# Rework of the output tail: last chunk's scale moved to the Vector engine through a shared helper, and ScalarE gating and normalising split into two loops

A Trainium2 kernel in raw Bass, reviewed for correctness before it was run.

## The reference

~~~python
import numpy as np
import jax
import jax.numpy as jnp
def _softmax(x, axis=-1):
    return jax.nn.softmax(x, axis=axis)
def _gelu(x):
    return jax.nn.gelu(x, approximate=True)
def _silu(x):
    return jax.nn.silu(x)
def _sigmoid(x):
    return jax.nn.sigmoid(x)
def _layernorm(x, axis=-1, eps=1e-05):
    m = jnp.mean(x, axis=axis, keepdims=True)
    v = jnp.var(x, axis=axis, keepdims=True)
    return (x - m) / jnp.sqrt(v + eps)
def _scatter_add(tgt, idx, src, axis=0):
    return tgt.at[idx].add(src)
def _segment_sum(src, seg, n):
    return jax.ops.segment_sum(src, seg, n)
kernel_name = 'mk_adaln_d1_jaxref_r8_f5c877'
def setup_inputs(seed: int=0):
    np.random.seed(seed)
    _w = jnp.asarray
    def _L0_attn_setup():
        import jax, jax.numpy as jnp
        import numpy as np
        B, T, C = (4, 256, 128)
        H, D = (16, 64)
        MAX_REL = 16
        NUM_BUCKETS = 2 * MAX_REL + 1
        key = jax.random.key(seed)
        ks = jax.random.split(key, 7)
        x = jax.random.normal(ks[0], (B, T, C), dtype=jnp.float32)
        Wq = jax.random.normal(ks[1], (H, C, D), dtype=jnp.float32) * 0.02
        Wk = jax.random.normal(ks[2], (H, C, D), dtype=jnp.float32) * 0.02
        Wv = jax.random.normal(ks[3], (H, C, D), dtype=jnp.float32) * 0.02
        Wp = jax.random.normal(ks[4], (H * D, C), dtype=jnp.float32) * 0.02
        bp = jnp.zeros((C,), dtype=jnp.float32)
        rel_table = jax.random.normal(ks[5], (NUM_BUCKETS, H), dtype=jnp.float32) * 0.02
        return {'x': x, 'Wq': Wq, 'Wk': Wk, 'Wv': Wv, 'Wp': Wp, 'bp': bp, 'rel_table': rel_table}
    _L0_attn_in = _L0_attn_setup()
    def _L0_ffn_setup():
        import math
        import jax, jax.numpy as jnp
        import numpy as np
        E = 8
        TOPK = 2
        CF = 1.25
        EPS = 1e-05
        NEG = -1e+30
        def _layer_norm(x, gamma, beta):
            mu = jnp.mean(x, axis=-1, keepdims=True)
            var = jnp.mean((x - mu) ** 2, axis=-1, keepdims=True)
            return (x - mu) * jax.lax.rsqrt(var + EPS) * gamma + beta
        key = jax.random.key(seed)
        ks = jax.random.split(key, 8)
        B, S, H, F = (4, 256, 128, 512)
        hidden_states = jax.random.normal(ks[0], (B, S, H), jnp.float32)
        token_mask = jnp.ones((B, S), jnp.int32)
        Wr = jax.random.normal(ks[1], (H, E), jnp.float32) * 0.001
        br = jnp.zeros((E,), jnp.float32)
        W1 = jax.random.normal(ks[2], (E, H, F), jnp.float32) * (1.0 / np.sqrt(H))
        b1 = jax.random.normal(ks[3], (E, F), jnp.float32) * 0.01
        W2 = jax.random.normal(ks[4], (E, F, H), jnp.float32) * (1.0 / np.sqrt(F))
        b2 = jax.random.normal(ks[5], (E, H), jnp.float32) * 0.01
        gamma = jnp.ones((H,), jnp.float32)
        beta = jnp.zeros((H,), jnp.float32)
        return {'hidden_states': hidden_states, 'Wr': Wr, 'br': br, 'W1': W1, 'b1': b1, 'W2': W2, 'b2': b2, 'gamma': gamma, 'beta': beta, 'token_mask': token_mask}
    _L0_ffn_in = _L0_ffn_setup()
    _L0_c = _w((lambda *s: np.random.randn(*s).astype(np.float32) * 0.05)(8, 128))
    _L0_wmod = _w((lambda *s: np.random.randn(*s).astype(np.float32) * 0.05)(128, 6 * 128) * 128 ** (-0.5))
    _d = {'L0_attn_x': _L0_attn_in['x'], 'L0_attn_Wq': _L0_attn_in['Wq'], 'L0_attn_Wk': _L0_attn_in['Wk'], 'L0_attn_Wv': _L0_attn_in['Wv'], 'L0_attn_Wp': _L0_attn_in['Wp'], 'L0_attn_bp': _L0_attn_in['bp'], 'L0_attn_rel_table': _L0_attn_in['rel_table'], 'L0_ffn_Wr': _L0_ffn_in['Wr'], 'L0_ffn_br': _L0_ffn_in['br'], 'L0_ffn_W1': _L0_ffn_in['W1'], 'L0_ffn_b1': _L0_ffn_in['b1'], 'L0_ffn_W2': _L0_ffn_in['W2'], 'L0_ffn_b2': _L0_ffn_in['b2'], 'L0_ffn_gamma': _L0_ffn_in['gamma'], 'L0_ffn_beta': _L0_ffn_in['beta'], 'L0_ffn_token_mask': _L0_ffn_in['token_mask'], 'L0_c': _L0_c, 'L0_wmod': _L0_wmod}
    _x0 = _d['L0_attn_x']
    _d['L0_attn_x'] = jax.random.normal(jax.random.fold_in(jax.random.key(seed), 1), (8, 256, 128), dtype=_x0.dtype)
    del _x0
    return _d
def reference(L0_attn_x, L0_attn_Wq, L0_attn_Wk, L0_attn_Wv, L0_attn_Wp, L0_attn_bp, L0_attn_rel_table, L0_ffn_Wr, L0_ffn_br, L0_ffn_W1, L0_ffn_b1, L0_ffn_W2, L0_ffn_b2, L0_ffn_gamma, L0_ffn_beta, L0_ffn_token_mask, L0_c, L0_wmod):
    def _L0_attn_ref(x, Wq, Wk, Wv, Wp, bp, rel_table):
        import jax, jax.numpy as jnp
        import numpy as np
        B, T, C = (4, 256, 128)
        H, D = (16, 64)
        MAX_REL = 16
        NUM_BUCKETS = 2 * MAX_REL + 1
        Tq = x.shape[1]
        pos = jnp.arange(Tq)
        rel = pos[None, :] - pos[:, None]
        idx = jnp.clip(rel + MAX_REL, 0, NUM_BUCKETS - 1)
        bias = rel_table[idx]
        bias = jnp.transpose(bias, (2, 0, 1))
        q = jnp.einsum('btc,hcd->bhtd', x, Wq)
        k = jnp.einsum('btc,hcd->bhtd', x, Wk)
        v = jnp.einsum('btc,hcd->bhtd', x, Wv)
        scale = 1.0 / jnp.sqrt(jnp.float32(D))
        scores = jnp.einsum('bhtd,bhsd->bhts', q, k) * scale + bias[None]
        causal = jnp.tril(jnp.ones((Tq, Tq), dtype=bool))
        scores = jnp.where(causal[None, None], scores, jnp.float32(-jnp.inf))
        w = jax.nn.softmax(scores, axis=-1)
        out = jnp.einsum('bhts,bhsd->bhtd', w, v)
        out = jnp.transpose(out, (0, 2, 1, 3)).reshape(x.shape[0], Tq, H * D)
        return out @ Wp + bp
    def _L0_ffn_ref(hidden_states, Wr, br, W1, b1, W2, b2, gamma, beta, token_mask):
        import math
        import jax, jax.numpy as jnp
        import numpy as np
        E = 8
        TOPK = 2
        CF = 1.25
        EPS = 1e-05
        NEG = -1e+30
        def _layer_norm(x, gamma, beta):
            mu = jnp.mean(x, axis=-1, keepdims=True)
            var = jnp.mean((x - mu) ** 2, axis=-1, keepdims=True)
            return (x - mu) * jax.lax.rsqrt(var + EPS) * gamma + beta
        B, S, H = hidden_states.shape
        x = hidden_states.reshape(-1, H)
        N = x.shape[0]
        logits = x @ Wr + br
        top_vals, top_idx = jax.lax.top_k(logits, TOPK)
        w = jax.nn.softmax(top_vals, axis=-1)
        flat_idx = top_idx.reshape(-1)
        flat_tok = jnp.repeat(jnp.arange(N), TOPK)
        w_flat = w.reshape(-1)
        cap = max(int(math.ceil(N / E * CF)), 1)
        key_mat = jnp.where(flat_idx[None, :] == jnp.arange(E)[:, None], w_flat[None, :], NEG)
        kv, ki = jax.lax.top_k(key_mat, cap)
        valid = kv > NEG / 2
        tok = flat_tok[ki]
        gate = jnp.where(valid, w_flat[ki], 0.0)
        xe = x[tok]
        h1 = jnp.einsum('ech,ehf->ecf', xe, W1) + b1[:, None, :]
        h1 = jax.nn.gelu(h1, approximate=False)
        y = jnp.einsum('ecf,efh->ech', h1, W2) + b2[:, None, :]
        out = jnp.zeros_like(x).at[tok.reshape(-1)].add((y * gate[..., None]).reshape(-1, H))
        out = out.reshape(B, S, H) + hidden_states
        return _layer_norm(out, gamma, beta)
    x = L0_attn_x
    mod = (_silu(L0_c) @ L0_wmod).reshape(L0_c.shape[0], 6, 1, -1)
    sa, ca, ga, sb, cb, gb = (mod[:, 0], mod[:, 1], mod[:, 2], mod[:, 3], mod[:, 4], mod[:, 5])
    ga = (2 * (ga >= 0) - 1) * jnp.maximum(jnp.abs(ga), 0.25)
    gb = (2 * (gb >= 0) - 1) * jnp.maximum(jnp.abs(gb), 0.25)
    h = _layernorm(x, axis=-1) * (1 + ca) + sa
    x = x + ga * _L0_attn_ref(h, L0_attn_Wq, L0_attn_Wk, L0_attn_Wv, L0_attn_Wp, L0_attn_bp, L0_attn_rel_table)
    h = _layernorm(x, axis=-1) * (1 + cb) + sb
    x = x + gb * _L0_ffn_ref(h, L0_ffn_Wr, L0_ffn_br, L0_ffn_W1, L0_ffn_b1, L0_ffn_W2, L0_ffn_b2, L0_ffn_gamma, L0_ffn_beta, L0_ffn_token_mask)
    return x
_drawn_inputs = setup_inputs
def setup_inputs(seed=0):
    import zlib
    import numpy as np
    out = dict(_drawn_inputs(seed))
    spreads = {'L0_attn_bp': (0.0, 0.311),
     'L0_ffn_br': (0.0, 0.1),
     'L0_ffn_gamma': (1.0, 0.2),
     'L0_ffn_beta': (0.0, 0.31)}
    factors = {'L0_attn_Wq': 8.0,
     'L0_attn_Wk': 8.0,
     'L0_attn_Wv': 8.0,
     'L0_attn_Wp': 8.0,
     'L0_attn_rel_table': 8.0,
     'L0_ffn_b1': 64.0,
     'L0_ffn_b2': 64.0}
    for name, (base, spread) in spreads.items():
        noise = np.random.default_rng([zlib.crc32(name.encode()), seed]).standard_normal(out[name].shape)
        drawn = base * np.exp(spread * noise) if base else spread * noise
        out[name] = jnp.asarray(drawn.astype(out[name].dtype))
    for name, factor in factors.items():
        out[name] = (out[name] * factor).astype(out[name].dtype)
    return out
~~~

## The kernel before

This version passed the check below.

Parts that the change does not touch are left out, as marked.

~~~python
import concourse.bass as bass
from concourse import mybir
from contextlib import ExitStack
def adaln_attention_moe_kernel(nc, x, Wq, Wk, Wv, Wp, bp, rel_table, Wr, br, W1, b1, W2, b2,
                               gamma, beta, c, wmod, out):
    f32 = mybir.dt.float32
    f32r = mybir.dt.float32r
    bf16 = mybir.dt.bfloat16
    i32 = mybir.dt.int32
    ALU = mybir.AluOpType
    ACT = mybir.ActivationFunctionType
    X = mybir.AxisListType.X
    B, T, C = x.shape
    H, _, D = Wq.shape
    E, _, F = W1.shape
    P = 128
    REL = 16
    NT = B * T // P
    TPB = T // P
    assert (T, C, D, H, TPB) == (256, P, 64, 16, 2)
    CAP = -(-B * T * 5 // (4 * E))
    SLOTS = E * CAP
    TRASH = SLOTS
    NOWHERE = 2 * B * T
    SLOT_TILES = SLOTS // P
    PAIR = 2 * CAP // P
    HALF = CAP % P
    assert 2 * CAP == PAIR * P and 2 * HALF == P
    HG = 4
    NHG = H // HG
    GROUPS = B * NHG
    UNROLL = 2 * NHG
    FT = F // P
    EPS = 1e-5
    NEG = -1e30
    SCALE = float(D) ** -0.5
    BAND = P + T - 1
    BITS = 30
    DIGIT = 3
    ROUNDS = BITS // DIGIT
    CANDS = 2 ** DIGIT - 1
    ROUND_UNROLL = 5
    MODS = 6
    OUT_CHUNKS = 4
    SA, CA, GA, SB, CB, GB = range(MODS)
    ctx = ExitStack()
    with ctx:
        def sb(name, shape, dt=f32, within=ctx):
            return within.enter_context(nc.sbuf_tensor(name, shape, dt))
        def sem(name):
            return ctx.enter_context(nc.semaphore(name))
        mod_dram = nc.dram_tensor("mod_dram", [B, MODS * C], f32, kind="Internal").ap()
        band_dram = nc.dram_tensor("band_dram", [H, BAND], f32, kind="Internal").ap()
        h2_dram = nc.dram_tensor("h2_dram", [B * T, C], f32, kind="Internal").ap()
        ye_dram = nc.dram_tensor("ye_dram", [B * T * 2, C], f32, kind="Internal").ap()
# ... lines 56 to 70 left out
        NEWTON = 3
# ... lines 72 to 97 left out
        HI, LO = 0, 1
# ... lines 99 to 138 left out
        w2_sb = sb("w2_sb", [P, E, FT, C])
        y_got = sb("y_got", [P, NT, 2, C])
        lane_is = sb("lane_is", [P, 2, NT, P], bf16)
        tile_is = sb("tile_is", [P, 2, NT, SLOT_TILES])
# ... lines 143 to 146 left out
        y_sb = sb("y_sb", [P, E // 2, PAIR, C])
        ggb = sb("ggb", [P, B, C])
        xgb = sb("xgb", [P, NT, C])
        out_sb = sb("out_sb", [P, NT, C])
        banks = ctx.enter_context(nc.psum_tensor("banks", [P, 8, 512], f32))
        KU, SP_, TP, OB, AUX, HT0 = (0, 1), (2, 3), (4, 5), 6, 7, 2
# ... lines 153 to 180 left out
        ln2_pool, ln2_dve = sem("ln2_pool"), sem("ln2_dve")
        attn_made, x2_made, norm2_made, h2_kept = (
            sem("attn_made"), sem("x2_made"), sem("norm2_made"), sem("h2_kept"))
        pool_chain = sem("pool_chain")
        top_made, e1_made = sem("top_made"), sem("e1_made")
        search_chain, compared, count_ready = sem("search_chain"), sem("compared"), sem("count_ready")
        masks_made, prefix_ready = sem("masks_made"), sem("prefix_ready")
        sel_made, pos_ready = sem("sel_made"), sem("pos_ready")
        ld_xe = [sem(f"ld_xe{q}") for q in range(E // 2)]
        st_h2, y_sent = sem("st_h2"), sem("y_sent")
        tiles_known, val_made, lanes_made = sem("tiles_known"), sem("val_made"), sem("lanes_made")
        held_ready, token_made, row_made = sem("held_ready"), sem("token_made"), sem("row_made")
        ld_y = [sem(f"ld_y{s}") for s in range(OUT_CHUNKS)]
        ggb_made, gates_made, fin_gated, fin_main, fin_chain, fin_stats, fin_norm, fin_scaled = (
            sem(n) for n in ("ggb_made", "gates_made", "fin_gated", "fin_main", "fin_chain", "fin_stats",
                             "fin_norm", "fin_scaled"))
        x_ready, x_copied = sem("x_ready"), sem("x_copied")
        f_ready, gelu_done = sem("f_ready"), sem("gelu_done")
        y_ready, y_copied = sem("y_ready"), sem("y_copied")
        out_made, st_out = sem("out_made"), sem("st_out")
        block = ctx.enter_context(nc.Block())
        def both(ap):
            return ap.unsqueeze(1).to_broadcast([P, TPB, C])
        LAG_S, LAG_T, LAG_U, LAG_O = 2, 3, 4, 5
        TRANSPOSES, G_IN_STEP = (0, 1, 2, 3, 8, 9), ((), (8, 9), (10, 11, 12), (13,))
        CONSTS = 9 + CANDS
        W_BANK = (4, 5, 6, 7, 4, 5, 6, 7, 4, 5, 6, 4, 5, 6)
        STEPS = GROUPS + 2 * NHG + 1
        def each_slot_tile(ap):
            return ap.unsqueeze(3).to_broadcast([P, 2, NT, SLOT_TILES])
        def y_tiles(e):
            whole, mid = PAIR // 2, PAIR // 2
            if e % 2 == 0:
                return [(t, 0, P) for t in range(whole)] + [(mid, 0, HALF)]
            return [(mid, HALF, P)] + [(t, 0, P) for t in range(mid + 1, PAIR)]
        def flip(ap):
            return ap.rearrange("p (t n) -> p t n", n=P)[:, :, ::-1]
        def heads_of(q):
            k = (q - 4) if q < 8 else (q - 10)
            return slice(k % 2 + 8 * (k // 2), k % 2 + 8 * (k // 2) + 7, 2)
        class Links:
            def __init__(self, eng, chain, base=0, alone=False):
                self.eng, self.chain, self.count, self.alone = eng, chain, base, alone
            def __call__(self, ins):
                self.count = self.count + 1
                ins.then_inc(self.chain, 1)
                self.eng.wait_ge(self.chain, reached(self.eng, self.count) if self.alone else self.count)
        wait_register = {}
        def reached(eng, value):
            if not isinstance(value, int):
                if eng not in wait_register:
                    wait_register[eng] = eng.alloc_register("reached")
                eng.reg_mov(wait_register[eng], value)
                value = wait_register[eng]
            eng.wait_ge(id_made, 1)
            return value
        def pT_part(r, a, k):
            part = pT1[:, r, a, :, :] if k == 2 else pT0[:, r, a, 2 * k:2 * k + 2, :]
            return part.rearrange("p h t -> p (h t)")
        def w_at(at):
            return at // NHG
        def has(at, lag):
            return 0 <= at - lag < GROUPS
        def attention(eng, step):
            for m in range(UNROLL):
                step(m, m, m // NHG)
            with eng.Fori(1, GROUPS // UNROLL) as i:
                for j in range(UNROLL):
                    step(UNROLL * i + j, UNROLL + j, 2 * i + j // NHG)
# ... lines 250 to 252 left out
        def _(sp):
# ... lines 254 to 279 left out
            sp.dma_start(ye_dram.rearrange("(p a) n -> p a n", p=P),
                         zeros[:, :].unsqueeze(1).to_broadcast([P, 2 * NT, C])).then_inc(zero_st, 16)
            sp.wait_ge(h2_kept, B)
            sp.dma_start(h2_dram.rearrange("(t p) n -> p t n", p=P), hn[:, 0:NT, :]).then_inc(st_h2, 16)
            sp.wait_ge(lg_copied, B + 1)
            sp.dma_start(w1_sb[:, :, :], W1.rearrange("e c f -> c e f")).then_inc(ld_w1, 16)
            sp.dma_start(w2_sb[:, :, :, :], W2.rearrange("e (f p) c -> p e f c", p=P)).then_inc(ld_w2, 16)
            sp.wait_ge(y_sent, 16 * PAIR * E // 2)
            n = NT // OUT_CHUNKS
            by_token = ye_dram.rearrange("(t p k) n -> p t k n", p=P, k=2)
            for s in range(OUT_CHUNKS):
                sp.dma_start(y_got[:, n * s:n * (s + 1), :, :], by_token[:, n * s:n * (s + 1), :, :]
                             ).then_inc(ld_y[s], 16)
            for s in range(OUT_CHUNKS):
                sp.wait_ge(out_made, s + 1)
                sp.dma_start(out.rearrange("b (t p) n -> p (b t) n", p=P)[:, n * s:n * (s + 1), :],
                             out_sb[:, n * s:n * (s + 1), :]).then_inc(st_out, 16)
            sp.wait_ge(st_out, 16 * OUT_CHUNKS)
        @block.gpsimd
        def _(pool):
            nc.gpsimd.memset(ident[:, :], 0.0).then_inc(id_set, 1)
            nc.gpsimd.memset(ones_bf[:, :], 1.0).then_inc(const_made, 1)
            pool.wait_ge(id_set, 1)
            nc.gpsimd.affine_select(out=ident[:, :], in_=ident[:, :], compare_op=ALU.not_equal,
                                    fill=1.0, base=0, pattern=[[-1, P]], channel_multiplier=1
                                    ).then_inc(id_made, 1)
            nc.gpsimd.memset(zeros[:, :], 0.0).then_inc(zero_set, 1)
            nc.gpsimd.memset(h2_cur[:, :, :], 0.0).then_inc(h2_made, 1)
            pool.wait_ge(const_made, 1)
            nc.gpsimd.affine_select(out=before_bf[:, :], in_=ones_bf[:, :], compare_op=ALU.is_gt,
                                    fill=0.0, base=0, pattern=[[1, P]], channel_multiplier=-1
# ... lines 311 to 325 left out
            nc.gpsimd.memset(cand[:, 0, :], 0).then_inc(const_made, 1)
            t_, s_ = nc.gpsimd.tensor_tensor, nc.gpsimd.tensor_scalar
            def input_of(b):
                links = Links(pool, hn_chain, 4 * (b - 1))
                hb, xb = hn[:, 2 * b:2 * b + TPB, :], xr[:, 2 * b:2 * b + TPB, :]
                def each(ap):
                    return ap[:, 2 * b:2 * b + TPB].unsqueeze(2).to_broadcast([P, TPB, C])
                links(t_(hb, xb, each(mv[:, :, 0]), op=ALU.subtract))
                links(t_(hb, hb, each(rstd[:, :]), op=ALU.mult))
                links(t_(hb, hb, both(mod[:, b, CA, :]), op=ALU.mult))
                links(t_(hb, hb, both(mod[:, b, SA, :]), op=ALU.add))
            def step(m, at, w):
                if at == 0:
                    pool.wait_ge(stats_made, 1)
                    pool.wait_ge(ld_mod0, 16)
                if at == 1:
                    pool.wait_ge(ld_modr, 16)
                b = w - 2
                late = w_at(at) >= 2
                links = Links(pool, ln2_pool, LN2_POOL_LINKS * b, alone=True)
                def mods(k):
                    return mod[:, bass.ds(b, 1), k, :].to_broadcast([P, TPB, C])
                if at % NHG == 2 and late:
                    xb = xr[:, bass.ds(2 * b, TPB), :]
                    pool.wait_ge(attn_made, reached(pool, b + 1))
                    links(t_(gtmp[:, 1, :, :], gtmp[:, 0, :, :], mods(GA), op=ALU.mult))
                    t_(xb, xb, gtmp[:, 1, :, :], op=ALU.add).then_inc(x2_made, 1)
                if has(at, LAG_S):
                    n, r = m - LAG_S, at % 2
                    for k, (lo, hi) in enumerate(((0, P), (P, P + T))):
                        pool.wait_ge(inv_made, reached(pool, 2 * n + k + 1))
                        part = S2[:, r, :, lo:hi]
                        t_(part, part, rowinv[:, r, HG * k:HG * k + HG].unsqueeze(2)
                           .to_broadcast([P, HG, hi - lo]), op=ALU.mult).then_inc(normed, 1)
                if at % NHG == 0 and has(at, 0):
                    pool.wait_ge(hT_copied, reached(pool, w + 1))
                    if w_at(at) >= 2:
                        pool.wait_ge(s_ready, reached(pool, 3 * (m - 5) + 3))
                    for k in (HI, LO):
                        nc.gpsimd.tensor_copy(hTq[:, w_at(at) % 2, k, :].rearrange("p (t n) -> p t n", n=P),
# ... lines 366 to 368 left out
                if at == B - 1:
                    nc.gpsimd.memset(hn[:, NT:, :], 0.0).then_inc(hn_chain, 4)
                if at % NHG == 3 and late:
                    links.count = LN2_POOL_LINKS * b + 1
                    pool.wait_ge(h2T_ready, reached(pool, w - 1))
                    pool.wait_ge(norm2_made, reached(pool, b + 1))
                    links(t_(gtmp[:, 1, :, :], gtmp[:, 0, :, :], mods(CB), op=ALU.mult))
                    t_(h2_cur[:, :, :], gtmp[:, 1, :, :], mods(SB), op=ALU.add).then_inc(h2_made, 1)
                    pool.wait_ge(h2_made, reached(pool, b + 2))
                    nc.gpsimd.tensor_copy(hn[:, bass.ds(2 * b, TPB), :], h2_cur[:, :, :]).then_inc(h2_kept, 1)
            attention(pool, step)
            pool.wait_ge(ld_small, 16 * 6)
            def per_batch(ap):
                return ap.unsqueeze(1).to_broadcast([P, B, C])
            t_(ggb[:, :, :], mod[:, :, GB, :], per_batch(gamma_bc[:, :]), op=ALU.mult).then_inc(ggb_made, 1)
            t_(out_sb[:, 0:B, :], mod[:, :, GB, :], per_batch(beta_bc[:, :]), op=ALU.mult).then_inc(ggb_made, 1)
            pool.wait_ge(ggb_made, 2)
            t_(xgb[:, :, :].rearrange("p (b t) n -> p b t n", t=TPB),
               xr[:, :, :].rearrange("p (b t) n -> p b t n", t=TPB),
               out_sb[:, 0:B, :].unsqueeze(2).to_broadcast([P, B, TPB, C]), op=ALU.add).then_inc(ggb_made, 1)
            pool.wait_ge(tiles_known, 1)
            for a in range(2):
                t_(tile_val[:, :, :, a, :], tile_is[:, :, :, :], each_slot_tile(digit[:, a, :, :]), op=ALU.mult
                   ).then_inc(val_made, 1)
            pool.wait_ge(st_h2, 16)
            pool.wait_ge(token_made, 1)
            for q in range(E // 2):
                for t in range(PAIR):
                    nc.gpsimd.indirect_dma_start(
                        out=xe_sb[:, q, t, :], out_offset=None, in_=h2_dram,
                        in_offset=bass.IndirectOffsetOnAxis(ap=token_of[:, 1, PAIR * q + t:PAIR * q + t + 1], axis=0),
                        bounds_check=B * T - 1, oob_is_err=False).then_inc(ld_xe[q], 16)
            pool.wait_ge(row_made, 1)
            pool.wait_ge(zero_st, 16)
            for q in range(E // 2):
                for t in range(PAIR):
                    pool.wait_ge(y_copied, 4 * q + (1, 1, 3, 4, 4)[t])
                    nc.gpsimd.indirect_dma_start(
                        out=ye_dram, out_offset=bass.IndirectOffsetOnAxis(
                            ap=row_of[:, PAIR * q + t:PAIR * q + t + 1], axis=0),
                        in_=y_sb[:, q, t, :], in_offset=None, bounds_check=NOWHERE - 1, oob_is_err=False
                    ).then_inc(y_sent, 16)
            n = NT // OUT_CHUNKS
            for s in range(OUT_CHUNKS):
                part = hn[:, n * s:n * (s + 1), :].rearrange("p (b t) n -> p b t n", t=TPB)
                bs = slice(n * s // TPB, n * (s + 1) // TPB)
                pool.wait_ge(fin_norm, n * (s + 1))
                t_(part, part, ggb[:, bs, :].unsqueeze(2).to_broadcast([P, n // TPB, TPB, C]), op=ALU.mult
                   ).then_inc(fin_scaled, 1)
                if s < OUT_CHUNKS - 1:
                    pool.wait_ge(fin_scaled, s + 1)
                    tiles = slice(n * s, n * (s + 1))
                    t_(out_sb[:, tiles, :], hn[:, tiles, :], xgb[:, tiles, :], op=ALU.add).then_inc(out_made, 1)
        @block.scalar
        def _(act):
            act.dma_start(xr[:, 0:TPB, :], x[0].rearrange("(t p) n -> p t n", p=P)).then_inc(ld_x0, 16)
            act.dma_start(tabT[:, :], rel_table.rearrange("r h -> h r"), allow_slow_non_contiguous=True).then_inc(ld_tab, 16)
            act.dma_start(bp_bc[:, :], bp.partition_broadcast(P)).then_inc(ld_tab, 16)
            act.wait_ge(ld_c, 16)
            nc.scalar.activation(silu[:, 0, :], cT[:, :], ACT.Exp, scale=-1.0).then_inc(silu_exp, 1)
            def weights_out(q):
                act.wait_ge(wt_ready, q + 1)
                src = banks[:, W_BANK[q], :]
                if q in TRANSPOSES:
                    dst = {0: wqT, 1: wkT, 4: wvT}[q // 2][:, 4 * (q % 2):4 * (q % 2) + 4, :]
                    nc.scalar.activation(dst.rearrange("p g n -> p (g n)"), src, ACT.Copy).then_inc(wT_copied, 1)
                else:
                    dst = (A_r if q < 8 else G_r)[:, HI, heads_of(q), :]
                    nc.scalar.activation(dst, src.rearrange("p (g n) -> p g n", g=4), ACT.Copy,
                                         scale=SCALE if q < 8 else 1.0).then_inc(wt_high, 1)
            for q in range(8):
                weights_out(q)
            def step(m, at, w):
                def exps(ks):
                    if not has(at, LAG_S):
                        return
                    n, r = m - LAG_S, at % 2
                    for k in ks:
                        h = k % HG
                        part = S2[:, r, h, P:P + T] if k // HG else S2[:, r, h, 0:P]
                        act.wait_ge(biased, 2 * HG * n + k + 1)
                        nc.scalar.activation(part, part, ACT.Exp, scale=-1.0,
                                             bias=rowmin[:, r, k:k + 1],
                                             accum_out=rowsum[:, r, k:k + 1]).then_inc(expd, 1)
                def t_part(k):
                    if not has(at, LAG_T):
                        return
                    n, r = m - LAG_T, (at - LAG_T) % 2
                    act.wait_ge(t_ready, 3 * n + k + 1)
                    if at - LAG_T >= 2:
                        act.wait_ge(u_ready, 2 * (m - 5) + 2)
                    nc.scalar.activation(pT_part(r, HI, k), banks[:, TP[(3 * (at - LAG_T) + k) % 2], :],
                                         ACT.Copy).then_inc(t_high, 1)
                def u_part(k):
                    if not has(at, LAG_U):
                        return
                    n = m - LAG_U
                    act.wait_ge(u_ready, 2 * n + k + 1)
                    if at - LAG_U >= 2:
                        act.wait_ge(o_ready, m - 5)
                    nc.scalar.activation(uT[:, at % 2, HI, 2 * k:2 * k + 2, :].rearrange("p h t -> p (h t)"),
                                         banks[:, KU[k], :], ACT.Copy).then_inc(u_high, 1)
# ... lines 471 to 473 left out
                t_part(0)
                u_part(1)
                exps((6, 7))
                t_part(1)
                t_part(2)
                if has(at, 0):
                    for k in range(2):
                        act.wait_ge(k_ready, 2 * m + k + 1)
                        if at >= 2:
                            act.wait_ge(s_ready, 3 * (m - 2) + 3)
                        nc.scalar.activation(
                            kT[:, at % 2, HI, 2 * k:2 * k + 2, :].rearrange("p h t -> p (h t)"),
                            banks[:, KU[k], :], ACT.Copy).then_inc(k_high, 1)
                if at < len(G_IN_STEP):
                    for q in G_IN_STEP[at]:
                        weights_out(q)
                if at % NHG == 0 and 2 <= w_at(at) < B + 2:
                    act.wait_ge(o_ready, m - 4)
                    nc.scalar.activation(oT[:, :].rearrange("p (t n) -> p t n", n=P),
                                         flip(banks[:, OB, 0:T]), ACT.Copy).then_inc(oT_copied, 1)
            attention(act, step)
            act.wait_ge(top_made, 1)
            nc.scalar.activation(rv[:, E1, :], rv[:, SPARE, :], ACT.Exp).then_inc(e1_made, 1)
            for e in range(E):
                for f in range(FT):
                    act.wait_ge(f_ready, FT * e + f + 1)
                    if e >= 2:
                        act.wait_ge(y_ready, e - 1)
                    nc.scalar.activation(gT[:, e % 2, f, :], banks[:, 2 + f, 0:CAP], ACT.Gelu,
                                         bias=b1_sb[:, e, f:f + 1]).then_inc(gelu_done, 1)
            n = NT // OUT_CHUNKS
            for s in range(OUT_CHUNKS + 1):
                if s < OUT_CHUNKS:
                    act.wait_ge(ld_y[s], 16)
                    act.wait_ge(gates_made, 1)
                    for t in range(n * s, n * (s + 1)):
                        nc.scalar.activation(y_got[:, t, 1, :], y_got[:, t, 1, :], ACT.Identity,
                                             scale=rv[:, G2, t:t + 1]).then_inc(fin_gated, 1)
                if s >= 1:
                    act.wait_ge(fin_stats, s)
                    for t in range(n * (s - 1), n * s):
                        nc.scalar.activation(hn[:, t, :], hn[:, t, :], ACT.Identity, scale=rstd[:, t:t + 1],
                                             bias=rv[:, SPARE, t:t + 1]).then_inc(fin_norm, 1)
        @block.tensor
        def _(pe):
            mm, tr = nc.tensor.matmul, nc.tensor.transpose
            pe.wait_ge(const_made, CONSTS)
            pe.wait_ge(id_made, 1)
            def weights(q):
                if q in TRANSPOSES:
                    pe.wait_ge(ld_w if q < 4 else ld_wp, 32)
                    if q >= 8:
                        pe.wait_ge(wt_low, 2)
                    w_ = wqk[:, q // 2, :, :] if q < 4 else wv[:, :, :]
                elif q < 8:
                    pe.wait_ge(wT_copied, 4)
                else:
                    pe.wait_ge(wT_copied, 6)
                    pe.wait_ge(wt_low, 5 if q == 13 else 4)
                for g in range(4):
                    out_ = banks[:, W_BANK[q], g * P:(g + 1) * P]
                    if q in TRANSPOSES:
                        gg = 4 * (q % 2) + g
                        last = tr(out_, w_[:, 2 * gg:2 * gg + 2, :].rearrange("p h d -> p (h d)"), ident[:, :])
                        continue
                    h = range(H)[heads_of(q)][g]
                    lo = D * (h % 2)
                    l, r = (wkT, wqT) if q < 8 else (wvT, wp_sb)
                    last = mm(out_, l[lo:lo + D, h // 2, :], r[lo:lo + D, h // 2, :], start=True, stop=True)
                last.then_inc(wt_ready, 1)
            pe.wait_ge(silu_made, 1)
            pe.wait_ge(ld_mod, 16)
            for k, (lo, hi) in enumerate(((0, 512), (512, MODS * C))):
# ... lines 547 to 746 left out
        def _(dve):
# ... lines 748 to 793 left out
            statistics(0, NT, rstd_all[:, :])
            v.tensor_copy(rstd[:, :], rstd_all[:, :]).then_inc(stats_made, 1)
            def weight_low(q):
                dve.wait_ge(wt_high, q - 3 if q < 8 else q - 5)
# ... lines 798 to 842 left out
            def step(m, at, w):
                def bias(k):
                    if not has(at, LAG_S):
                        return
# ... lines 847 to 870 left out
                def u_low(k):
# ... lines 872 to 874 left out
                    part = [uT[:, at % 2, a, 2 * k:2 * k + 2, :].rearrange("p h t -> p (h t)") for a in (HI, LO)]
                    low(part[LO], banks[:, KU[k], :], part[HI]).then_inc(u_copied, 1)
                def inverse(k):
                    if not has(at, LAG_S):
                        return
                    n, r, part = m - LAG_S, at % 2, slice(HG * k, HG * k + HG)
                    dve.wait_ge(expd, 2 * HG * n + HG * (k + 1))
                    v.reciprocal(rowinv[:, r, part], rowsum[:, r, part]).then_inc(inv_made, 1)
                new = at % NHG == 2 and w_at(at) < B
                par = (w_at(at) + 1) % 2
                if new:
                    dve.wait_ge(hn_chain, 4 * (w + 1))
                    dve.wait_ge(hT_ready, w + 1)
                    dve.wait_ge(hr_low, w + 1)
                    v.tensor_copy(h_cur[:, :, :], hn[:, bass.ds(2 * (w + 1), TPB), :]).then_inc(hcur_made, 1)
                if at == LAG_S:
                    dve.wait_ge(ld_bias, 16)
# ... lines 892 to 932 left out
                if has(at, 0):
                    for k in range(2):
                        dve.wait_ge(k_high, 2 * m + k + 1)
                        part = [kT[:, at % 2, a, 2 * k:2 * k + 2, :].rearrange("p h t -> p (h t)")
                                for a in (HI, LO)]
                        low(part[LO], banks[:, KU[k], :], part[HI]).then_inc(k_copied, 1)
                        ln2(at, w)
                ln2(at, w, LN2_OPS if at % NHG == 3 else 1)
# ... lines 941 to 971 left out
            best_expert(r(LG2), M2, OH2)
            v.tensor_tensor(tok(SPARE), tok(M2), tok(M1), op=ALU.subtract).then_inc(top_made, 1)
            dve.wait_ge(e1_made, 1)
            link(v.tensor_scalar(tok(ONEP), tok(E1), 1.0, None, op0=ALU.add))
# ... lines 976 to 982 left out
            SEARCH_LINKS = 5
            with dve.Fori(0, ROUNDS // ROUND_UNROLL) as i:
                linked = Links(dve, search_chain, SEARCH_LINKS * ROUND_UNROLL * i)
                for u in range(ROUND_UNROLL):
# ... lines 987 to 989 left out
                    for k in range(2):
                        part = slice(k * NT // 2, (k + 1) * NT // 2)
                        v.tensor_tensor(passing[:, part, :, :],
                                        r(KEY)[:, part, :].unsqueeze(2).to_broadcast([P, NT // 2, CANDS, E]),
                                        candf[:, 1:, :].unsqueeze(1).to_broadcast([P, NT // 2, CANDS, E]), op=ALU.is_ge
                                        ).then_inc(compared, 1)
                    linked(v.tensor_scalar(incs[:, :, :], incs[:, :, :], DIGIT, None, op0=ALU.logical_shift_right))
# ... lines 997 to 1002 left out
                    linked(v.tensor_tensor(candf[:, 0, :], best[:, 0, :], candf[:, 0, :], op=ALU.max))
            thr = cand[:, 0, :].bitcast(f32).unsqueeze(1).to_broadcast([P, NT, E])
            link(v.tensor_tensor(r(MASKED), r(KEY), thr, op=ALU.is_gt))
            link(v.tensor_tensor(r(EQF), r(KEY), thr, op=ALU.is_equal))
# ... lines 1007 to 1011 left out
            pref = banks[:, 1, 0:NT * E].rearrange("p (t e) -> p t e", e=E)
            link(v.tensor_tensor(r(PREF), pref, ngt[:, :].unsqueeze(1).to_broadcast([P, NT, E]), op=ALU.add))
            link(v.scalar_tensor_tensor(r(TMP), r(PREF), CAP - 0.5, r(EQF), op0=ALU.is_lt, op1=ALU.mult))
            link(v.tensor_tensor(r(SEL), r(TMP), r(MASKED), op=ALU.add))
# ... lines 1016 to 1021 left out
            def twice(k):
                return rt[:, k:k + 1, :, :].to_broadcast([P, 2, NT, E])
            tmps = rt[:, TMP:TMP2 + 1, :, :]
            link(v.tensor_tensor(tmps, both_oh, twice(SLOT), op=ALU.mult))
            link(v.tensor_reduce(rv[:, SL:SL2 + 1, :], tmps, axis=X, op=ALU.add))
            link(v.tensor_scalar(slot_i[:, 0, :, :], rv[:, SL:SL2 + 1, :], float(TRASH), None, op0=ALU.add))
            log_p = P.bit_length() - 1
            link(v.tensor_scalar(slot_i[:, 1, :, :], slot_i[:, 0, :, :], log_p, None, op0=ALU.logical_shift_right))
            link(v.tensor_scalar(slot_i[:, 2, :, :], slot_i[:, 0, :, :], P - 1, None, op0=ALU.bitwise_and))
            link(v.tensor_copy(slot_f[:, :, :, :], slot_i[:, 1:3, :, :]))
            v.tensor_tensor(tile_is[:, :, :, :], each_slot_tile(slot_f[:, 0, :, :]),
                            tile_iota[:, :].unsqueeze(1).unsqueeze(1).to_broadcast([P, 2, NT, SLOT_TILES]),
                            op=ALU.is_equal).then_inc(tiles_known, 1)
            for c4 in range(2 * NT // 4):
                k, t = divmod(4 * c4, NT)
                v.tensor_tensor(lane_is[:, k, t:t + 4, :],
                                slot_f[:, 1, k, t:t + 4].unsqueeze(2).to_broadcast([P, 4, P]),
                                lane_iota[:, :].unsqueeze(1).to_broadcast([P, 4, P]), op=ALU.is_equal
                                ).then_inc(lanes_made, 1)
            dve.wait_ge(held_ready, 1)
# ... lines 1042 to 1050 left out
            link(v.tensor_tensor(tmps, both_oh, twice(SEL), op=ALU.mult))
            link(v.tensor_reduce(rv[:, SE:SE2 + 1, :], tmps, axis=X, op=ALU.add))
            v.tensor_tensor(rv[:, G1:G2 + 1, :], rv[:, W0:W1_ + 1, :], rv[:, SE:SE2 + 1, :], op=ALU.mult
                            ).then_inc(gates_made, 1)
            dve.wait_ge(gates_made, 1)
            for e in range(E + 1):
                if e < E and e % 2 == 0:
# ... lines 1058 to 1062 left out
                if e >= 1:
                    d = e - 1
                    dve.wait_ge(y_ready, d + 1)
                    bank = banks[:, 6 + d % 2, 0:3 * C].rearrange("p (t n) -> p t n", t=3)
                    tiles = y_tiles(d)
                    for ks in ((0, 1), (2,)) if d % 2 == 0 else ((0,), (1, 2)):
                        tile, first_row, end_row = tiles[ks[0]]
                        v.tensor_tensor(y_sb[first_row:end_row, d // 2, tile:tile + len(ks), :],
                                        bank[first_row:end_row, ks[0]:ks[-1] + 1, :],
                                        b2_bc[first_row:end_row, d, :].unsqueeze(1)
                                        .to_broadcast([end_row - first_row, len(ks), C]), op=ALU.add
                                        ).then_inc(y_copied, 1)
            n = NT // OUT_CHUNKS
            def chunk_sums(s):
                part = slice(n * s, n * (s + 1))
                ts = range(n * s, n * (s + 1))
                dve.wait_ge(ld_y[s], 16)
                for t in ts:
                    last = v.scalar_tensor_tensor(hn[:, t, :], y_got[:, t, 0, :], rv[:, G1, t:t + 1],
                                                  hn[:, t, :], op0=ALU.mult, op1=ALU.add)
                    if t < ts[-1]:
                        yield
                last.then_inc(fin_main, 1)
                yield
                dve.wait_ge(fin_main, 4 * s + 1)
                dve.wait_ge(fin_gated, n * (s + 1))
                v.tensor_tensor(hn[:, part, :], hn[:, part, :], y_got[:, part, 1, :], op=ALU.add).then_inc(fin_main, 1)
                yield
                dve.wait_ge(fin_main, 4 * s + 2)
                for t in ts:
                    last = v.bn_stats(stats[:, t, :], hn[:, t, :])
                    if t < ts[-1]:
                        yield
                last.then_inc(fin_main, 1)
                yield
                dve.wait_ge(fin_main, 4 * s + 3)
                for t in ts:
                    last = v.bn_aggr(mv[:, t, :], stats[:, t, :])
                    if t < ts[-1]:
                        yield
                last.then_inc(fin_main, 1)
                yield
            def chunk_rstd(s):
                part = slice(n * s, n * (s + 1))
                ops = list(rsqrt_ops(rstd[:, part], nwt[:, 1, part], nwt[:, 2, part], nwt[:, 0, part], mv[:, part, 1]))
                dve.wait_ge(fin_main, 4 * s + 4)
                for k, op in enumerate(ops):
                    op().then_inc(fin_chain, 1)
                    yield
                    dve.wait_ge(fin_chain, len(ops) * s + k + 1)
                v.scalar_tensor_tensor(rv[:, SPARE, part], mv[:, part, 0], -1.0, rstd[:, part],
                                       op0=ALU.mult, op1=ALU.mult).then_inc(fin_stats, 1)
                yield
            for s in range(OUT_CHUNKS + 1):
                sums = chunk_sums(s) if s < OUT_CHUNKS else iter(())
                steps = chunk_rstd(s - 1) if s >= 1 else iter(())
                running = [sums, steps]
                while running:
                    running = [g for g in running if next(g, sums) is None]
            part = slice(n * (OUT_CHUNKS - 1), NT)
            dve.wait_ge(fin_scaled, OUT_CHUNKS)
            dve.wait_ge(ggb_made, 3)
            v.tensor_tensor(out_sb[:, part, :], hn[:, part, :], xgb[:, part, :], op=ALU.add).then_inc(out_made, 1)
_INS = ['L0_attn_x', 'L0_attn_Wq', 'L0_attn_Wk', 'L0_attn_Wv', 'L0_attn_Wp', 'L0_attn_bp',
        'L0_attn_rel_table', 'L0_ffn_Wr', 'L0_ffn_br', 'L0_ffn_W1', 'L0_ffn_b1', 'L0_ffn_W2',
        'L0_ffn_b2', 'L0_ffn_gamma', 'L0_ffn_beta', 'L0_c', 'L0_wmod']
_OUTS = [((8, 256, 128), 'float32')]
def kernel(**inputs):
    import numpy as _np
    import concourse.bacc as _bacc
    from concourse import mybir as _mybir
    from concourse.bass_utils import run_bass_kernel_spmd as _run
    nc = _bacc.Bacc("TRN2", target_bir_lowering=False, num_devices=1)
    arrays, args = {}, []
    for name in _INS:
        a = _np.ascontiguousarray(inputs[name])
        arrays[f"in_{name}_dram"] = a
        args.append(nc.dram_tensor(f"in_{name}_dram", a.shape, _mybir.dt.from_np(a.dtype), kind="ExternalInput").ap())
    for i, (shape, dtype) in enumerate(_OUTS):
        dt = _mybir.dt.from_np(_np.dtype(dtype))
        args.append(nc.dram_tensor(f"out_{i}_dram", shape, dt, kind="ExternalOutput").ap())
    adaln_attention_moe_kernel(nc, *args)
    r = _run(nc, [arrays], core_ids=[0])
    got = tuple(r.results[0][f"out_{i}_dram"] for i in range(len(_OUTS)))
    return got[0]
~~~

## The change

The tail of the kernel gates the expert rows, normalises them, scales by `gamma*gb` and adds the residual, in four chunks of four token tiles. The change puts the scale-and-add pair into one helper, `to_output`. GpSimd runs it for chunks 0 to 2 and VectorE runs it for the last chunk, so the final multiply no longer sits on the slower engine. ScalarE now gates all sixteen tiles first and then normalises all sixteen, with one wait per chunk.

~~~diff
--- before.py
+++ after.py
@@ -207,8 +207,17 @@
         W_BANK = (4, 5, 6, 7, 4, 5, 6, 7, 4, 5, 6, 4, 5, 6)
         STEPS = GROUPS + 2 * NHG + 1
         def each_slot_tile(ap):
             return ap.unsqueeze(3).to_broadcast([P, 2, NT, SLOT_TILES])
+        def to_output(eng, tensor_tensor, s):
+            n = NT // OUT_CHUNKS
+            tiles, bs = slice(n * s, n * (s + 1)), slice(n * s // TPB, n * (s + 1) // TPB)
+            part = hn[:, tiles, :].rearrange("p (b t) n -> p b t n", t=TPB)
+            eng.wait_ge(fin_norm, n * (s + 1))
+            tensor_tensor(part, part, ggb[:, bs, :].unsqueeze(2).to_broadcast([P, n // TPB, TPB, C]),
+                          op=ALU.mult).then_inc(fin_scaled, 1)
+            eng.wait_ge(fin_scaled, s + 1)
+            tensor_tensor(out_sb[:, tiles, :], hn[:, tiles, :], xgb[:, tiles, :], op=ALU.add).then_inc(out_made, 1)
         def y_tiles(e):
             whole, mid = PAIR // 2, PAIR // 2
             if e % 2 == 0:
                 return [(t, 0, P) for t in range(whole)] + [(mid, 0, HALF)]
@@ -408,18 +417,10 @@
                             ap=row_of[:, PAIR * q + t:PAIR * q + t + 1], axis=0),
                         in_=y_sb[:, q, t, :], in_offset=None, bounds_check=NOWHERE - 1, oob_is_err=False
                     ).then_inc(y_sent, 16)
             n = NT // OUT_CHUNKS
-            for s in range(OUT_CHUNKS):
-                part = hn[:, n * s:n * (s + 1), :].rearrange("p (b t) n -> p b t n", t=TPB)
-                bs = slice(n * s // TPB, n * (s + 1) // TPB)
-                pool.wait_ge(fin_norm, n * (s + 1))
-                t_(part, part, ggb[:, bs, :].unsqueeze(2).to_broadcast([P, n // TPB, TPB, C]), op=ALU.mult
-                   ).then_inc(fin_scaled, 1)
-                if s < OUT_CHUNKS - 1:
-                    pool.wait_ge(fin_scaled, s + 1)
-                    tiles = slice(n * s, n * (s + 1))
-                    t_(out_sb[:, tiles, :], hn[:, tiles, :], xgb[:, tiles, :], op=ALU.add).then_inc(out_made, 1)
+            for s in range(OUT_CHUNKS - 1):
+                to_output(pool, t_, s)
         @block.scalar
         def _(act):
             act.dma_start(xr[:, 0:TPB, :], x[0].rearrange("(t p) n -> p t n", p=P)).then_inc(ld_x0, 16)
             act.dma_start(tabT[:, :], rel_table.rearrange("r h -> h r"), allow_slow_non_contiguous=True).then_inc(ld_tab, 16)
@@ -500,21 +501,20 @@
                     if e >= 2:
                         act.wait_ge(y_ready, e - 1)
                     nc.scalar.activation(gT[:, e % 2, f, :], banks[:, 2 + f, 0:CAP], ACT.Gelu,
                                          bias=b1_sb[:, e, f:f + 1]).then_inc(gelu_done, 1)
+            act.wait_ge(gates_made, 1)
             n = NT // OUT_CHUNKS
-            for s in range(OUT_CHUNKS + 1):
-                if s < OUT_CHUNKS:
-                    act.wait_ge(ld_y[s], 16)
-                    act.wait_ge(gates_made, 1)
-                    for t in range(n * s, n * (s + 1)):
-                        nc.scalar.activation(y_got[:, t, 1, :], y_got[:, t, 1, :], ACT.Identity,
-                                             scale=rv[:, G2, t:t + 1]).then_inc(fin_gated, 1)
-                if s >= 1:
-                    act.wait_ge(fin_stats, s)
-                    for t in range(n * (s - 1), n * s):
-                        nc.scalar.activation(hn[:, t, :], hn[:, t, :], ACT.Identity, scale=rstd[:, t:t + 1],
-                                             bias=rv[:, SPARE, t:t + 1]).then_inc(fin_norm, 1)
+            for t in range(NT):
+                if t % n == 0:
+                    act.wait_ge(ld_y[t // n], 16)
+                nc.scalar.activation(y_got[:, t, 1, :], y_got[:, t, 1, :], ACT.Identity,
+                                     scale=rv[:, G2, t:t + 1]).then_inc(fin_gated, 1)
+            for t in range(NT):
+                if t % n == 0:
+                    act.wait_ge(fin_stats, t // n + 1)
+                nc.scalar.activation(hn[:, t, :], hn[:, t, :], ACT.Identity, scale=rstd[:, t:t + 1],
+                                     bias=rv[:, SPARE, t:t + 1]).then_inc(fin_norm, 1)
         @block.tensor
         def _(pe):
             mm, tr = nc.tensor.matmul, nc.tensor.transpose
             pe.wait_ge(const_made, CONSTS)
@@ -1118,12 +1118,10 @@
                 steps = chunk_rstd(s - 1) if s >= 1 else iter(())
                 running = [sums, steps]
                 while running:
                     running = [g for g in running if next(g, sums) is None]
-            part = slice(n * (OUT_CHUNKS - 1), NT)
-            dve.wait_ge(fin_scaled, OUT_CHUNKS)
             dve.wait_ge(ggb_made, 3)
-            v.tensor_tensor(out_sb[:, part, :], hn[:, part, :], xgb[:, part, :], op=ALU.add).then_inc(out_made, 1)
+            to_output(dve, v.tensor_tensor, OUT_CHUNKS - 1)
 _INS = ['L0_attn_x', 'L0_attn_Wq', 'L0_attn_Wk', 'L0_attn_Wv', 'L0_attn_Wp', 'L0_attn_bp',
         'L0_attn_rel_table', 'L0_ffn_Wr', 'L0_ffn_br', 'L0_ffn_W1', 'L0_ffn_b1', 'L0_ffn_W2',
         'L0_ffn_b2', 'L0_ffn_gamma', 'L0_ffn_beta', 'L0_c', 'L0_wmod']
 _OUTS = [((8, 256, 128), 'float32')]
~~~

## The check

The check is the build for the chip, then a run in the instruction-level simulator with its race detector on. The run must end, and the outputs must be finite and agree with the reference within bounds. The ways it can end:

A. it passes
B. a data race: two accesses to the same memory (SBUF, PSUM or DRAM) that nothing orders, a PSUM bank conflict among them
C. a semaphore race: a wait that different increments can meet, or an increment or clear that is not ordered with a wait and can change what the wait sees
D. deadlock or hang: instructions wait on each other for ever, whether the build finds the cycle, the simulator stops, or the run times out
E. NaN or inf turns up in an output or on the way
F. wrong values: finite, but they differ from the reference by more than the check allows
G. a read of memory that was never written or still holds another tile's data, or an access out of bounds
H. the build refuses the kernel: no space, an operand or instruction that the hardware rules do not allow, or a check of the builder such as low-precision accumulation
I. the chip stops the program with an error

## The review, before the run

Sizes: NT = 16, OUT_CHUNKS = 4, n = 4, TPB = 2. Each chunk is [128, 4, 128], viewed as [P, 2, 2, C].

**`fin_scaled`.** Before, all four increments came from GpSimd, in its program order. Now GpSimd makes three (s = 0..2) and VectorE makes one (s = 3), all through the same line `op=ALU.mult).then_inc(fin_scaled, 1)`.

VectorE's multiply is held only by `eng.wait_ge(fin_norm, n * (s + 1))`, that is 16, and `dve.wait_ge(ggb_made, 3)`. `fin_norm` comes from ScalarE alone, and ScalarE waits only on `fin_stats`, `fin_gated`'s inputs and `ld_y`. Nothing in that chain waits for a GpSimd multiply of the tail. VectorE's increment is therefore unordered with all three of GpSimd's.

GpSimd waits `eng.wait_ge(fin_scaled, s + 1)`. For s = 2 it wants 3. That can be its own three increments, or its first two plus VectorE's. In the second case the add reads chunk 2 of `hn` while the multiply that writes it may be in flight. The Trainium skill's GPSIMD page says a following Pool instruction is not held back by the previous one's completion, so this wait is the intended guard. The waits for 1 and 2 have the same ambiguity.

Rough timing makes this more than formal. A ScalarE activation on 128 elements with two pointer operands takes about 0.48 µs before overlap, so four take under 2 µs. A two-input GpSimd op on 512 elements takes about 1.1 µs, so a chunk pair takes about 2.2 µs. If statistics run ahead, `fin_norm` reaches 16 while GpSimd is still near chunk 1 or 2. VectorE's wait for 4 is sound, because it needs every increment.

**`out_made`.** GpSimd makes three increments and VectorE one. SP waits `sp.wait_ge(out_made, s + 1)` and stores chunk s. The old `dve.wait_ge(fin_scaled, OUT_CHUNKS)` followed GpSimd's multiply of chunk 3, which GpSimd issued after its add of chunk 2. That put VectorE's increment last. Now `fin_scaled` = 4 implies only that GpSimd's multiply of chunk 2 is done, not its add. SP's wait for 3 can be met by GpSimd's two plus VectorE's one, and SP would then store chunk 2 of `out_sb` before it is written. This is a second semaphore with the same fault.

**`fin_norm`, `fin_gated`.** ScalarE alone makes 16 of each. The waits are 4, 8, 12, 16. Safe.

**`fin_stats`.** VectorE makes four, and ScalarE waits `t // n + 1`. Safe.

**Deadlock.** Gates need `ld_y` and `gates_made` only. `chunk_sums` needs `fin_gated`. The norm loop needs `fin_stats`. VectorE waits on `fin_norm` only after all statistics are issued. There is no cycle, and the totals suffice.

**`hn`.** VectorE writes the sums, `bn_stats` finishes before `fin_stats`, ScalarE normalises, and then the multiply waits on `fin_norm`. Chunk 3 is safe on VectorE. Its add waits for the full 4.

**`ggb`, `xgb`.** VectorE now reads `ggb` too, and `ggb_made` ≥ 3 precedes the call. Safe. GpSimd read its own `xgb` under the `fin_scaled` guard, so that ordering is weakened as well.

**`y_got`, `rv[SPARE]`, `rstd`.** These are per-chunk columns with waits as before; hoisting `gates_made` is harmless.

**Shapes and build.** The broadcast of `ggb` gives [P, 2, 2, 128], fp32 in SBUF. Every name in `to_output` is defined before the block. Numerics are unchanged.

Least trust: the two shared counters inside `to_output`, `fin_scaled` first. Values would probably come out right in a lucky order, but a race detector should object to a wait that either engine's increment can satisfy.

A 5%, B 11%, C 79%, D 1%, E 0.5%, F 2%, G 0.5%, H 0.5%, I 0.5%.

Forecast: C.

## The result

The version failed with a semaphore race.

~~~text
SemaphoreRace: DVE (I-5593) increments semaphore 201:fin_scaled from 3 to 4 and is not ordered after Pool (I-711)'s wait for it >= 1, which can be met by Pool (I-709) (incremented it to 1) and also by this update: on hardware the wait may pass after either.
~~~

## The repair

A later version passed the same check. Against the failing version:

~~~diff
--- before.py
+++ after.py
@@ -185,44 +185,44 @@
         top_made, e1_made = sem("top_made"), sem("e1_made")
         search_chain, compared, count_ready = sem("search_chain"), sem("compared"), sem("count_ready")
         masks_made, prefix_ready = sem("masks_made"), sem("prefix_ready")
         sel_made, pos_ready = sem("sel_made"), sem("pos_ready")
         ld_xe = [sem(f"ld_xe{q}") for q in range(E // 2)]
         st_h2, y_sent = sem("st_h2"), sem("y_sent")
         tiles_known, val_made, lanes_made = sem("tiles_known"), sem("val_made"), sem("lanes_made")
         held_ready, token_made, row_made = sem("held_ready"), sem("token_made"), sem("row_made")
         ld_y = [sem(f"ld_y{s}") for s in range(OUT_CHUNKS)]
-        ggb_made, gates_made, fin_gated, fin_main, fin_chain, fin_stats, fin_norm, fin_scaled = (
+        ggb_made, gates_made, fin_gated, fin_main, fin_chain, fin_stats, fin_norm, scaled_pool, scaled_dve = (
             sem(n) for n in ("ggb_made", "gates_made", "fin_gated", "fin_main", "fin_chain", "fin_stats",
-                             "fin_norm", "fin_scaled"))
+                             "fin_norm", "scaled_pool", "scaled_dve"))
         x_ready, x_copied = sem("x_ready"), sem("x_copied")
         f_ready, gelu_done = sem("f_ready"), sem("gelu_done")
         y_ready, y_copied = sem("y_ready"), sem("y_copied")
-        out_made, st_out = sem("out_made"), sem("st_out")
+        out_made, last_made, st_out = sem("out_made"), sem("last_made"), sem("st_out")
         block = ctx.enter_context(nc.Block())
         def both(ap):
             return ap.unsqueeze(1).to_broadcast([P, TPB, C])
         LAG_S, LAG_T, LAG_U, LAG_O = 2, 3, 4, 5
         TRANSPOSES, G_IN_STEP = (0, 1, 2, 3, 8, 9), ((), (8, 9), (10, 11, 12), (13,))
         CONSTS = 9 + CANDS
         W_BANK = (4, 5, 6, 7, 4, 5, 6, 7, 4, 5, 6, 4, 5, 6)
         STEPS = GROUPS + 2 * NHG + 1
         def each_slot_tile(ap):
             return ap.unsqueeze(3).to_broadcast([P, 2, NT, SLOT_TILES])
-        def to_output(eng, tensor_tensor, s):
+        def to_output(eng, tensor_tensor, s, scaled, made):
             n = NT // OUT_CHUNKS
             tiles, bs = slice(n * s, n * (s + 1)), slice(n * s // TPB, n * (s + 1) // TPB)
             part = hn[:, tiles, :].rearrange("p (b t) n -> p b t n", t=TPB)
             eng.wait_ge(fin_norm, n * (s + 1))
             tensor_tensor(part, part, ggb[:, bs, :].unsqueeze(2).to_broadcast([P, n // TPB, TPB, C]),
-                          op=ALU.mult).then_inc(fin_scaled, 1)
-            eng.wait_ge(fin_scaled, s + 1)
-            tensor_tensor(out_sb[:, tiles, :], hn[:, tiles, :], xgb[:, tiles, :], op=ALU.add).then_inc(out_made, 1)
+                          op=ALU.mult).then_inc(scaled, 1)
+            eng.wait_ge(scaled, s % (OUT_CHUNKS - 1) + 1)
+            tensor_tensor(out_sb[:, tiles, :], hn[:, tiles, :], xgb[:, tiles, :], op=ALU.add).then_inc(made, 1)
         def y_tiles(e):
             whole, mid = PAIR // 2, PAIR // 2
             if e % 2 == 0:
                 return [(t, 0, P) for t in range(whole)] + [(mid, 0, HALF)]
             return [(mid, HALF, P)] + [(t, 0, P) for t in range(mid + 1, PAIR)]
         def flip(ap):
             return ap.rearrange("p (t n) -> p t n", n=P)[:, :, ::-1]
         def heads_of(q):
             k = (q - 4) if q < 8 else (q - 10)
@@ -294,19 +294,19 @@
             sp.dma_start(w1_sb[:, :, :], W1.rearrange("e c f -> c e f")).then_inc(ld_w1, 16)
             sp.dma_start(w2_sb[:, :, :, :], W2.rearrange("e (f p) c -> p e f c", p=P)).then_inc(ld_w2, 16)
             sp.wait_ge(y_sent, 16 * PAIR * E // 2)
             n = NT // OUT_CHUNKS
             by_token = ye_dram.rearrange("(t p k) n -> p t k n", p=P, k=2)
             for s in range(OUT_CHUNKS):
                 sp.dma_start(y_got[:, n * s:n * (s + 1), :, :], by_token[:, n * s:n * (s + 1), :, :]
                              ).then_inc(ld_y[s], 16)
             for s in range(OUT_CHUNKS):
-                sp.wait_ge(out_made, s + 1)
+                sp.wait_ge(*((out_made, s + 1) if s < OUT_CHUNKS - 1 else (last_made, 1)))
                 sp.dma_start(out.rearrange("b (t p) n -> p (b t) n", p=P)[:, n * s:n * (s + 1), :],
                              out_sb[:, n * s:n * (s + 1), :]).then_inc(st_out, 16)
             sp.wait_ge(st_out, 16 * OUT_CHUNKS)
         @block.gpsimd
         def _(pool):
             nc.gpsimd.memset(ident[:, :], 0.0).then_inc(id_set, 1)
             nc.gpsimd.memset(ones_bf[:, :], 1.0).then_inc(const_made, 1)
             pool.wait_ge(id_set, 1)
             nc.gpsimd.affine_select(out=ident[:, :], in_=ident[:, :], compare_op=ALU.not_equal,
@@ -413,19 +413,19 @@
                 for t in range(PAIR):
                     pool.wait_ge(y_copied, 4 * q + (1, 1, 3, 4, 4)[t])
                     nc.gpsimd.indirect_dma_start(
                         out=ye_dram, out_offset=bass.IndirectOffsetOnAxis(
                             ap=row_of[:, PAIR * q + t:PAIR * q + t + 1], axis=0),
                         in_=y_sb[:, q, t, :], in_offset=None, bounds_check=NOWHERE - 1, oob_is_err=False
                     ).then_inc(y_sent, 16)
             n = NT // OUT_CHUNKS
             for s in range(OUT_CHUNKS - 1):
-                to_output(pool, t_, s)
+                to_output(pool, t_, s, scaled_pool, out_made)
         @block.scalar
         def _(act):
             act.dma_start(xr[:, 0:TPB, :], x[0].rearrange("(t p) n -> p t n", p=P)).then_inc(ld_x0, 16)
             act.dma_start(tabT[:, :], rel_table.rearrange("r h -> h r"), allow_slow_non_contiguous=True).then_inc(ld_tab, 16)
             act.dma_start(bp_bc[:, :], bp.partition_broadcast(P)).then_inc(ld_tab, 16)
             act.wait_ge(ld_c, 16)
             nc.scalar.activation(silu[:, 0, :], cT[:, :], ACT.Exp, scale=-1.0).then_inc(silu_exp, 1)
             def weights_out(q):
                 act.wait_ge(wt_ready, q + 1)
@@ -1114,19 +1114,19 @@
                                        op0=ALU.mult, op1=ALU.mult).then_inc(fin_stats, 1)
                 yield
             for s in range(OUT_CHUNKS + 1):
                 sums = chunk_sums(s) if s < OUT_CHUNKS else iter(())
                 steps = chunk_rstd(s - 1) if s >= 1 else iter(())
                 running = [sums, steps]
                 while running:
                     running = [g for g in running if next(g, sums) is None]
             dve.wait_ge(ggb_made, 3)
-            to_output(dve, v.tensor_tensor, OUT_CHUNKS - 1)
+            to_output(dve, v.tensor_tensor, OUT_CHUNKS - 1, scaled_dve, last_made)
 _INS = ['L0_attn_x', 'L0_attn_Wq', 'L0_attn_Wk', 'L0_attn_Wv', 'L0_attn_Wp', 'L0_attn_bp',
         'L0_attn_rel_table', 'L0_ffn_Wr', 'L0_ffn_br', 'L0_ffn_W1', 'L0_ffn_b1', 'L0_ffn_W2',
         'L0_ffn_b2', 'L0_ffn_gamma', 'L0_ffn_beta', 'L0_c', 'L0_wmod']
 _OUTS = [((8, 256, 128), 'float32')]
 def kernel(**inputs):
     import numpy as _np
     import concourse.bacc as _bacc
     from concourse import mybir as _mybir
     from concourse.bass_utils import run_bass_kernel_spmd as _run
~~~

## Which parts matter

Each of these was run through the same check:

- only the part of the repair at lines 200 to 200 (from `out_made, st_out = sem("out_made"), sem("st_out")`) of the failing version: failed with a semaphore race, as before
- the repair without its part at lines 303 to 303 (from `sp.wait_ge(out_made, s + 1)`) of the failing version: deadlocked ("DeadlockException: Deadlock detected! / simulate(): machine quiescent with 5 timeline(s) still parked — deadlock: /   core 0 I-5602: parked on SemWait { wait: SyncWait { sync_type: semaphore, id: 97, ant_name: Some("barrier_Pool_Activation_PE_DVE_SP_release"), wait_mode: sem_ge_imm, wait_value: Some(1), wait_reg: None }, receive_overhead_ns: 4 }")

## Why

The helper `to_output` ends its multiply with `op=ALU.mult).then_inc(fin_scaled, 1)` on whichever engine calls it. GpSimd calls it for s = 0, 1, 2, and VectorE calls it once with `to_output(dve, v.tensor_tensor, OUT_CHUNKS - 1)`. One counter therefore has two writers, while on GpSimd `eng.wait_ge(fin_scaled, s + 1)` is meant to say "my own multiply number s + 1 is done".

The message can be counted out. Pool I-709 takes the counter to 1, so it is the multiply of s = 0, and I-711 is the wait for 1 that follows it. VectorE's only increment of `fin_scaled` is the multiply of s = 3, which is I-5593.

Before that multiply VectorE waits for `dve.wait_ge(ggb_made, 3)` and for `fin_norm` at 16. All 16 increments of `fin_norm` come from ScalarE, whose tail waits for nothing from GpSimd's tail. So nothing places I-5593 after I-711, and the wait for 1 can be met by either increment.

In the simulated run VectorE's increment came last, "from 3 to 4". The checker objects to an order that is possible, not to one that occurred.

In the version before, GpSimd made all four increments of `fin_scaled`. VectorE's single increment of `out_made` came after `dve.wait_ge(fin_scaled, OUT_CHUNKS)`, and so after a GpSimd multiply issued behind GpSimd's last add. Moving the last multiply to VectorE removed both facts.

By the code, `out_made` is left with the same defect. VectorE's add follows `fin_scaled` at 4, which needs GpSimd's multiply of chunk 2 but not its add of chunk 2. SP's wait for 3 could then be met by two increments from GpSimd and one from VectorE. No message shown names `out_made`.

The repair gives each engine its own counters:
- `scaled_pool` and `scaled_dve` remove the reported race. The wait becomes `s % (OUT_CHUNKS - 1) + 1`, which is 1, 2, 3 on GpSimd and 1 on VectorE, so only the waiting engine's own multiplies can meet it.
- `last_made` takes VectorE's increment out of `out_made`. SP then waits for 1, 2, 3 of `out_made` and 1 of `last_made`.

This cures the ordering rather than quieting the check, because every one of these waits now has one possible set of increments.

The part runs fit this. Line 200 alone only declares `last_made`, leaves `fin_scaled` shared, and fails as before.

Without the part at line 303, SP makes three stores and then reaches `sp.wait_ge(out_made, s + 1)` asking for 4. GpSimd makes three increments, and VectorE's goes to `last_made`, so no instruction ever makes the fourth. The printed waiter sits on the closing barrier's release; the other four are not printed. The line at 303 is thus needed to match the moved increment.

Not settled: a version that splits only `fin_scaled` and keeps `out_made` shared was not run, so whether `out_made` would be reported is open. ScalarE's two loops are unchanged by the repair and passed with it, so they have no part in the fault.

## On a chip

For `fin_scaled` itself harm is not shown: the Trainium skill's GPSIMD page warns of stale reads when a Pool instruction reads partitions that a different core wrote, and here the add reads the same partitions, so each core reads its own writes. By the code, harm is possible through `out_made`: SP could store chunk 2 of `out_sb` before GpSimd's add has written it, giving a wrong output without an error (not run).

## The review in hindsight

The review forecast C and named the cause. What decided it was asking who increments `fin_scaled` after the change, then following VectorE's multiply back through `fin_norm` to ScalarE and finding no GpSimd multiply of the tail in that chain. It worked out the wait for 3 and added that "The waits for 1 and 2 have the same ambiguity"; the tool reported the wait for 1.

One point is flawed and one is incomplete. It wrote of `xgb` that "that ordering is weakened as well". VectorE's increment comes after `dve.wait_ge(ggb_made, 3)`, and the third increment of `ggb_made` is made by the write of `xgb`. Either increment of `fin_scaled` therefore still follows that write.

It also used the GPSIMD page to say that the wait guards GpSimd's add against its own multiply. The page's warning concerns partitions written by a different core. Multiply and add cover the same 128 partitions here, so that passage does not show harm. The verdict did not depend on it, since the ambiguity of the wait was enough.

The second suspicion, on `out_made`, follows from the code, and the repair splits that semaphore too, but no run isolates it.

## What to carry to other kernels

When work moves from one engine to another, or a shared helper gets a second calling engine, list again which engine makes each increment of every semaphore involved. A wait for a count names a particular event only if no other increment can arrive in its place; here the repair gave each engine its own semaphore. The checker can object even when the simulated order was harmless. When an increment moves to a new semaphore, check every wait that counted it, because such a wait may then never be met; the part run without line 303 deadlocked.
